# A change to a kernel

A Trainium2 kernel in raw Bass. Each change is traced through the code before it is run; then its result is given, and at the end why.

## The inputs

From the reference program:

~~~python
kernel_name = 'mk_conv_preact_d2_conv_nhwc128_r4_1607e8'
~~~

The reference program's inputs, by name, type and shape:

~~~text
x: float32 [1, 96, 96, 32]
L0_conv_mask: float32 [1, 96, 96]
L0_conv_ln_gamma: float32 [32]
L0_conv_ln_beta: float32 [32]
L0_conv_w_bias: float32 [4, 32]
L0_conv_wq: float32 [4, 32, 32]
L0_conv_wk: float32 [4, 32, 32]
L0_conv_wv: float32 [4, 32, 32]
L0_conv_wg: float32 [4, 32, 32]
L0_conv_bg: float32 [4, 32]
L0_conv_wo: float32 [32, 128]
L0_conv_bo: float32 [32]
L1_conv_mask: float32 [1, 96, 96]
L1_conv_ln_in_w: float32 [32]
L1_conv_ln_in_b: float32 [32]
L1_conv_a_g_w: float32 [32, 32]
L1_conv_a_g_b: float32 [32]
L1_conv_a_p_w: float32 [32, 32]
L1_conv_a_p_b: float32 [32]
L1_conv_b_g_w: float32 [32, 32]
L1_conv_b_g_b: float32 [32]
L1_conv_b_p_w: float32 [32, 32]
L1_conv_b_p_b: float32 [32]
L1_conv_g_w: float32 [32, 32]
L1_conv_g_b: float32 [32]
L1_conv_ln_out_w: float32 [32]
L1_conv_ln_out_b: float32 [32]
L1_conv_z_w: float32 [32, 32]
L1_conv_z_b: float32 [32]
~~~

## The kernel

This version passes the check below. Parts that the changes do not touch are left out, as marked.

~~~python
from contextlib import ExitStack
import concourse.bass as bass
from concourse import mybir
N = 96
C = 32
H = 4
HD = H * C
COPIES = 4
P = 128
TOKENS = N * N
GROUP = 4
BLOCKS = N // GROUP
GN = GROUP * N
# ... lines 14 to 20 stand in the diff
BANK = 512
QUADS = BLOCKS // 4
TRIO = 3
SETS = BLOCKS // TRIO
MASKED = 3
TRI_BANKS = C // GROUP
FIRST_STACK = 4
# ... lines 28 to 31 left out
def triangle_kernel(nc, x, mask0, gamma0, beta0, w_bias, wq, wk, wv, wg, bg, wo, bo,
# ... lines 33 to 40 left out
    with ctx:
        def sb(name, shape, dt=f32):
            return ctx.enter_context(nc.sbuf_tensor(name, shape, dt))
        def sem(name):
            return ctx.enter_context(nc.semaphore(name))
        maps = sb("maps", [N, 3, BLOCKS, GROUP, C])
        xt = maps[:, 0]
        res = sb("res", [N, BLOCKS, GROUP, C])
        work = maps[:, 1]
        square = maps[:, 2]
        gate_sb = sb("gate_sb", [N, BLOCKS, GROUP, C])
        x_stack = sb("x_stack", [P, GROUP, BLOCKS, N], f32r)
        ident = sb("ident", [P, P])
# ... lines 54 to 84 left out
        wv_st = sb("wv_st", [P, HD], f32r)
        wg_st = sb("wg_st", [P, HD], f32r)
# ... lines 87 to 90 left out
        wo_t = sb("wo_t", [HD, C])
        tri_z = sb("tri_z", [P, GROUP, C])
        tri_b = sb("tri_b", [P, PW + C], f32r)
        rows_hi = sb("rows_hi", [2, PW + C], f32r)
        lo_row = sb("lo_row", [2, 1])
        ones_r = sb("ones_r", [P, N], f32r)
# ... lines 97 to 103 stand in the diff
        bias_lo = sb("bias_lo", [P, 2, GROUP, H, N], f32r)
# ... lines 105 to 113 stand in the diff
        SHARED = max(3 * BLOCKS * N, 2 * C * N + BLOCKS * N)
        shared = sb("shared", [P, SHARED])
        x_t = shared[:, 0:BLOCKS * N].rearrange("p (b j) -> p b j", j=N)
        raw_t = x_t
        centered_t = shared[:, BLOCKS * N:2 * BLOCKS * N].rearrange("p (b j) -> p b j", j=N)
        squares_t = shared[:, 2 * BLOCKS * N:3 * BLOCKS * N].rearrange("p (b j) -> p b j", j=N)
        x_parts = shared[:, BLOCKS * N:3 * BLOCKS * N].rearrange("p (t b j) -> p t b j", t=2, j=N)
        ab = shared[0:N, 0:2 * C * N].rearrange("k (i t h) -> k i t h", t=2, h=C)
        zn_t = shared[:, 2 * C * N:2 * C * N + BLOCKS * N].rearrange("p (b j) -> p b j", j=N)
        tn_t = zn_t
        def by_blocks(v):
            return v.rearrange("j b f c -> j (b f c)").rearrange("j (b c f) -> j b c f", c=C, f=GROUP)
        def by_layer(v, layer):
            return v.rearrange("j b f c -> j b c f") if layer else by_blocks(v)
# ... lines 128 to 136 stand in the diff
        wg_wide = w_fourfold[:, (H + 1) * HD:(H + 2) * HD]
        free = g_sb.rearrange("p s f n -> p (s f n)")
        z_const = free[0:N, 0:HD]
        z_centering = free[:, HD:2 * HD]
# ... lines 141 to 163 stand in the diff
        weights_loaded = sem("weights_loaded")
        weights2_loaded = sem("weights2_loaded")
        ident_zeroed = sem("ident_zeroed")
        ident_made = sem("ident_made")
# ... lines 168 to 181 left out
        biased = sem("biased")
# ... lines 183 to 218 left out
        stacked_more = sem("stacked_more")
        bias_mm = sem("bias_mm")
        bias_copied = sem("bias_copied")
        bias_spread = sem("bias_spread")
        bias_ready = sem("bias_ready")
        bias_copy = sem("bias_copy")
        u_done = sem("u_done")
# ... lines 226 to 233 stand in the diff
        max_ready = sem("max_ready")
        exp_done = sem("exp_done")
        rden_ready = sem("rden_ready")
        probs_ready = sem("probs_ready")
        t_done = sem("t_done")
        t_ready = sem("t_ready")
        pv_done = sem("pv_done")
        o_ready = sem("o_ready")
        y_done = sem("y_done")
        y_added = sem("y_added")
# ... lines 244 to 255 left out
            return v.rearrange("(o c) -> o c", o=1)
        def need(eng, s, value):
            if value > 0:
                eng.wait_ge(s, value)
# ... lines 260 to 280 stand in the diff
            return (q + 4 * layer) % 8
        Z_AFTER = 5
# ... lines 283 to 289 stand in the diff
            return banks[GROUP * (n % 2) + f]
        def projections(n, at):
            first = GROUP * (n % 2)
            outs = psum[0:N, first * BANK:(first + GROUP) * BANK].rearrange("p (f x) -> p f x", f=GROUP)[:, :, 0:TRIO * PW]
            return outs.rearrange("p f (b c) -> p f b c", b=TRIO)[:, :, :, at]
        def trio(n):
            return slice(TRIO * n, TRIO * n + TRIO)
        def z_bank(q):
            return banks[4 + q] if q < 4 else banks[q - 2]
        def store(eng, f, quads):
            at = slice(4 * quads[0], 4 * quads[-1] + 4)
            eng.dma_start(out[0, f * BLOCKS:(f + 1) * BLOCKS][at].rearrange("b j c -> j b c"),
                          square[:, at, f, :]).then_inc(stored, 16)
        inverse = tok[:, 3].rearrange("j b f -> j (b f)").rearrange("j (f b) -> j b f", f=GROUP)
        def scale_gates(eng, q):
            at = slice(4 * q, 4 * q + 4)
            return eng.tensor_tensor(gate_sb[:, at], gate_sb[:, at], inverse[:, at].unsqueeze(3).to_broadcast([N, 4, GROUP, C]),
                                     ALU.mult)
        def add_residual(eng, q):
            at = slice(4 * q, 4 * q + 4)
# ... lines 310 to 312 left out
        def _(sp):
            for f in range(GROUP):
                sp.dma_start(xt[:, :, f, :],
                             x[0, f * BLOCKS:(f + 1) * BLOCKS].rearrange("b j c -> j b c")).then_inc(x_loaded[f], 16)
            for n, v in enumerate(norm_rows):
                sp.dma_start(norm_in[n:n + 1, :], row(v)).then_inc(weights_loaded, 16)
            sp.dma_start(mask1_in[:, :], mask1[0]).then_inc(weights2_loaded, 16)
            sp.dma_start(tri_in2[:, :], b_p_w).then_inc(weights2_loaded, 16)
            sp.dma_start(wz_in[:, :], z_w).then_inc(weights2_loaded, 16)
            for n, w in enumerate(tri_weights):
                sp.dma_start(tri_in[n * C:(n + 1) * C, :], w).then_inc(weights2_loaded, 16)
            for n, v in enumerate(tri_biases):
                sp.dma_start(rows_in[:, n * C:(n + 1) * C], row(v).to_broadcast([2, C])).then_inc(weights2_loaded, 16)
            def stack(at, blocks, done):
                for k in range(COPIES):
                    sp.dma_start(x_stack[k:P:COPIES, :, at:at + blocks, :].bitcast(f32).rearrange("c f b j -> c f (b j)"),
                                 x_parts[:, k % 2, at:at + blocks, :].rearrange("p b j -> p (b j)")).then_inc(done, 16)
            sp.wait_ge(mask_split, 3)
            for t in range(2):
                sp.dma_start(mask_flat[t * GROUP:(t + 1) * GROUP], mask_parts[:, t]).then_inc(mask_spread, 16)
            sp.wait_ge(parts_ready, FIRST_STACK // 4)
# ... lines 334 to 340 stand in the diff
                    sp.wait_ge(split_done, g + 1)
# ... lines 342 to 365 stand in the diff
                else:
                    sp.wait_ge(out_more, POOL_QUADS)
                for f in range(GROUP // 2):
                    store(sp, f, quads)
            sp.wait_ge(stored, 16 * len(PIECES) * GROUP)
        @block.gpsimd
        def _(pool):
            pool.memset(ident[:, :], 0.0).then_inc(ident_zeroed, 1)
            pool.wait_ge(ident_zeroed, 1)
            pool.affine_select(out=ident[:, :], in_=ident[:, :], compare_op=ALU.not_equal, fill=1.0,
                               base=0, pattern=[[-1, P]], channel_multiplier=1).then_inc(ident_made, 1)
            pool.wait_ge(mask_loaded, 16)
            pool.tensor_scalar(mask_v[:, :], mask_in[:, :], -1.0, INF, ALU.add, ALU.mult).then_inc(mask_split, 1)
            pool.wait_ge(mask_split, 1)
            pool.tensor_copy(mask_parts[:, 0].bitcast(f32r), mask_v[:, :]).then_inc(mask_split, 1)
            pool.wait_ge(mask_split, 2)
# ... lines 382 to 388 stand in the diff
                pool.wait_ge(zeroed, n + 1)
            pool.wait_ge(weights_loaded, WEIGHT_DMAS)
            for to, w in ((wk_wide, wk_in.rearrange("d h c -> d (h c)")), (wv_wide, wv_in[:, :]), (wg_wide, wg_in[:, :])):
                rows, columns = w.shape
                pool.tensor_copy(to.rearrange("p (c k) -> p c k", k=COPIES),
                                 w.unsqueeze(2).to_broadcast([rows, columns, COPIES])).then_inc(copied_fourfold, 1)
            for f in range(GROUP):
                pool.wait_ge(x_loaded[f], 16)
            for n in range(CHUNKS):
# ... lines 398 to 411 stand in the diff
                pool.wait_ge(gates_ready, 2 * n + 2)
                constant = z_const.rearrange("j (f c) -> j f c", f=GROUP)[:, None, :, :].to_broadcast([N, TRIO, GROUP, C])
                pool.tensor_tensor(product, gate_sb[:, trio(n)], constant, ALU.mult).then_inc(const_gated, 1)
                pool.wait_ge(const_gated, 2 * n + 1)
                pool.tensor_tensor(res[:, trio(n)], res[:, trio(n)], product, ALU.add).then_inc(const_gated, 1)
                pool.wait_ge(const_gated, 2 * n + 2)
            def add_squares():
                for n in range(1, TRI_BANKS - 1):
                    pool.wait_ge(tri_squared, n + 1)
                    need(pool, squares_added, n - 1)
                    pool.tensor_tensor(square_parts, squares[:, 0] if n == 1 else square_parts, squares[:, n],
                                       ALU.add).then_inc(squares_added, 1)
# ... lines 424 to 433 left out
        def _(act):
# ... lines 435 to 442 left out
            act.dma_start(bo_row[:, :], row(bo).to_broadcast([N, C])).then_inc(weights_loaded, 16)
            def raw_copy(q, layer):
                act.wait_ge(raw_transposed, QUADS * layer + q + 1)
                act.activation(raw_t[:, 4 * q:4 * q + 4].rearrange("p b j -> p (b j)"),
                               banks[raw_bank(q, layer)][:, 0:GN], ACT.Copy,
                               accum_out=stat[:, q:q + 1]).then_inc(raw_copied, 1)
            def load_table(n, function):
                act.activation(table[:, n:n + 1], ident[0:1, 0:1], function)
            def norm_front(layer):
# ... lines 452 to 456 left out
                act.activation(squares_t, raw_t, ACT.Square, bias=stat[:, QUADS + 1:QUADS + 2],
                               accum_out=stat[:, QUADS + 2:QUADS + 3]).then_inc(chan_squared, 1)
# ... lines 459 to 463 left out
                for q in range(QUADS):
                    act.wait_ge(d_done, QUADS * layer + q + 1)
                    act.activation(work[:, 4 * q:4 * q + 4].rearrange("j b f c -> j (b f c)"),
                                   banks[q][0:N, :], ACT.Square).then_inc(d_squared, 1)
                    if not layer and q < GROUP:
                        second_diagonals(q)
                if layer:
                    act.wait_ge(z_prep_mm, 1)
                    act.activation(z_centered, bank_w[:, 0:HD], ACT.Copy)
                    act.activation(z_const, bank_w[0:N, HD:2 * HD], ACT.Copy).then_inc(z_prep_copied, 1)
                act.wait_ge(var_ready, 2 * layer + 2)
                act.activation(tok[:, 2], tok[:, 1], ACT.Sqrt).then_inc(root_ready, 1)
            def first_weights():
                act.wait_ge(weights_loaded, WEIGHT_DMAS)
                act.activation(wq_in[:, :, :], wq_in[:, :, :], ACT.Copy, scale=float(C) ** -0.5).then_inc(wq_scaled, 1)
                act.activation(w_wide[0:H], wb_in[:, :].unsqueeze(2).to_broadcast([H, C, GROUP]), ACT.Copy)
                act.activation(norm_wide[:, :, :], norm_in[:, :].unsqueeze(2).to_broadcast([6, C, GROUP]),
                               ACT.Copy).then_inc(widened, 1)
            def first_copies():
                act.wait_ge(prep_mm, 1)
                act.activation(w_all[:, :], bank_w[:, 0:W_ALL], ACT.Copy).then_inc(prep_copied, 1)
                act.wait_ge(weights2_loaded, WEIGHT2_DMAS)
                act.activation(w_wide2, wz_in[:, :].unsqueeze(2).to_broadcast([C, C, GROUP]),
                               ACT.Copy).then_inc(widened, 1)
            def second_diagonals(f):
# ... lines 489 to 491 left out
                if f == GROUP - 1:
                    act.activation(mask1_t[:, :], bank_w[0:N, C:C + N], ACT.Copy).then_inc(prep2_copied, 1)
# ... lines 494 to 496 left out
            load_table(1, ACT.Exp)
            act.wait_ge(tri_stack_mm, 1)
            act.wait_ge(stacks_made, 3)
            act.activation(w_all[:, 0:PW + 2], bank_w[:, 0:PW + 2], ACT.Copy).then_inc(tri_stack_copied, 1)
            act.wait_ge(consts_made, CONSTS)
            act.wait_ge(prep_copied, 1)
            for f in range(GROUP):
                act.activation(wb_diag[:, :, f], w_all[:, 3 * HD:3 * HD + H], ACT.Copy, scale=members[:, f:f + 1])
            act.activation(gb[:, :], w_all[:, 3 * HD + H:3 * HD + H + 6], ACT.Copy).then_inc(scales_ready, 1)
            act.wait_ge(scales_ready, 1)
            for b in range(QUADS + BIAS_AFTER):
                if b < QUADS:
                    act.wait_ge(transposed, b + 1)
                    act.activation(x_t[:, 4 * b:4 * b + 4, :].rearrange("p b j -> p (b j)"), banks[6 + b % 2][:, 0:GN],
                                   ACT.Identity, scale=gb[:, 0:1], bias=gb[:, 1:2]).then_inc(x_t_ready, 1)
                if b >= BIAS_AFTER:
                    q = b - BIAS_AFTER
# ... lines 514 to 553 stand in the diff
            def zn_copy(q):
                act.wait_ge(transposed, QUADS + q + 1)
                act.activation(zn_t[:, 4 * q:4 * q + 4, :].rearrange("p b j -> p (b j)"), banks[6 + q % 2][:, 0:GN],
                               ACT.Identity, scale=w_all[:, PW:PW + 1], bias=w_all[:, PW + 1:PW + 2]).then_inc(zn_ready, 1)
            for q in range(QUADS):
                zn_copy(q)
            for n in range(SETS):
                act.wait_ge(values_masked, n + 1)
                need(act, ab_ready, n - 1)
                act.activation(gates_ab[:, n % 2], projections(n, slice(0, VALUES * C)), ACT.Sigmoid).then_inc(gates_ready, 1)
                act.activation(gate_sb[:, trio(n)].rearrange("j b f c -> j f b c"),
                               projections(n, slice(VALUES * C, GATES * C)), ACT.Sigmoid).then_inc(gates_ready, 1)
            load_table(4, ACT.Sqrt)
            for b in range(TRI_BANKS):
                act.wait_ge(deviated, b + 1)
                act.activation(squares[:, b], deviations[:, b], ACT.Square).then_inc(tri_squared, 1)
                act.activation(tri_t[:, :, b * GROUP:(b + 1) * GROUP, :].rearrange("p b h f -> p h f b"),
                               banks[4 + b % 4][0:N, 0:GN].rearrange("p (h f b) -> p h f b", h=GROUP, f=GROUP),
                               ACT.Copy).then_inc(tri_copied, 1)
            for q in range(QUADS):
                act.wait_ge(block_t, q + 1)
                act.activation(tn_t[:, 4 * q:4 * q + 4, :].rearrange("p b j -> p (b j)"), banks[q % 4][:, 0:GN],
                               ACT.Copy).then_inc(tn_ready, 1)
# ... lines 577 to 593 left out
        def _(dve):
# ... lines 595 to 606 left out
            dve.tensor_reduce(members[:, :], ident[:, :].rearrange("p (c f) -> p f c", f=GROUP), AX.X,
                              ALU.add).then_inc(consts_made, 1)
# ... lines 609 to 620 left out
            def norm_front(src, layer):
# ... lines 622 to 644 left out
                for q in range(QUADS):
                    at = slice(4 * q, 4 * q + 4)
# ... lines 647 to 651 left out
                for q in range(QUADS):
                    at = slice(4 * q, 4 * q + 4)
# ... lines 654 to 667 left out
            def z_preparation():
# ... lines 669 to 672 left out
                dve.tensor_copy(beta_wide, gb[:, 5:6].to_broadcast([P, N])).then_inc(z_prepared, 1)
# ... lines 674 to 684 left out
            def gate_z(q):
                at = slice(4 * q, 4 * q + 4)
# ... lines 687 to 692 left out
            def tri_statistics():
                for n in range(TRI_BANKS):
                    dve.wait_ge(tri_done, n + 1)
                    scores = banks[4 + n % 4][0:N, 0:GN].rearrange("j (h i) -> j h i", h=GROUP)
                    if n == 0:
                        link(dve.tensor_copy(pivot, scores[:, 0]))
                    dve.tensor_tensor(deviations[:, n], scores, pivot[:, None, :].to_broadcast([N, GROUP, N]),
                                      ALU.subtract).then_inc(deviated, 1)
# ... lines 701 to 708 left out
                link(dve.tensor_tensor(square_parts, square_parts, squares[:, TRI_BANKS - 1], ALU.add))
                link(dve.tensor_reduce(square_total, square_parts.rearrange("j h i -> j i h"), AX.X, ALU.add))
                link(dve.tensor_tensor(square_total, square_total, mean_square, ALU.add))
                dve.tensor_scalar(tok[:, 1].rearrange("j b f -> j (b f)"), square_total, 1.0 / C, EPS,
                                  ALU.mult, ALU.add).then_inc(var_ready, 1)
                gate_z(0).then_inc(z_gated, 1)
                dve.wait_ge(root_ready, 5)
                dve.reciprocal(tok[:, 3], tok[:, 2]).then_inc(root_inverted, 1)
                dve.wait_ge(root_inverted, 1)
            norm_front(xt, 0)
            for b in range(QUADS):
                at = slice(4 * b, 4 * b + 4)
                dve.wait_ge(x_t_ready, b + 1)
                link(dve.tensor_copy(x_parts[:, 0, at, :].bitcast(f32r), x_t[:, at, :]))
                dve.tensor_tensor(x_parts[:, 1, at, :].bitcast(f32r), x_t[:, at, :], x_parts[:, 0, at, :],
                                  ALU.subtract).then_inc(parts_ready, 1)
# ... lines 725 to 736 stand in the diff
            dve.tensor_tensor(bias_lo[0:N, 0, 0], pair_bias[:, :, :], bias_hi[0:N].bitcast(f32),
                              ALU.subtract).then_inc(bias_ready, 1)
# ... lines 739 to 787 stand in the diff
            mask_rows = mask1_t[:, :].rearrange("p (f b) -> p f b", f=GROUP)
            def mask_values(n):
                dve.wait_ge(proj_done, n + 1)
                need(dve, ab_ready, n + 1 - MASKED)
                dve.tensor_tensor(masked[n % MASKED], projections(n, slice(GATES * C, PW)),
                                  mask_rows[:, :, trio(n)].unsqueeze(3).to_broadcast([N, GROUP, TRIO, VALUES * C]),
                                  ALU.mult).then_inc(values_masked, 1)
            mask_values(0)
            for n in range(SETS):
# ... lines 797 to 800 left out
                dve.tensor_tensor(ab.rearrange("k (f b) t h -> k f b (t h)", f=GROUP)[:, :, trio(n)],
                                  masked[n % MASKED], gates_ab[:, n % 2], ALU.mult).then_inc(ab_ready, 1)
# ... lines 803 to 812 left out
        def _(pe):
# ... lines 814 to 816 left out
            def to_groups(at, w, moving):
                for f in range(GROUP):
                    mm = pe.matmul(bank_w[f * C:(f + 1) * C, at], w, moving, start=True, stop=True)
# ... lines 820 to 822 left out
            def raw_transposes(src, q, layer):
                for n in range(4):
                    mm = pe.transpose(banks[raw_bank(q, layer)][:, n * N:(n + 1) * N],
                                      src[:, 4 * q + n].rearrange("j f c -> j (f c)"), ident[0:N, 0:N])
                mm.then_inc(raw_transposed, 1)
            def norm_front(src, layer):
# ... lines 829 to 841 left out
                for q in range(QUADS):
                    for n in range(4):
                        mm = pe.matmul(banks[q][0:N, n * HD:(n + 1) * HD], centered_t[:, 4 * q + n, :],
# ... lines 845 to 853 left out
            def block_transposes(q, layer, read):
# ... lines 855 to 858 left out
                for n in range(4):
                    src = (square[:, 4 * q + n].rearrange("p f c -> p (f c)") if layer else
                           by_blocks(square)[:, 4 * q + n].rearrange("p c f -> p (c f)"))
                    mm = pe.transpose(banks[6 + q % 2][:, n * N:(n + 1) * N], src, ident[0:N, 0:N])
                mm.then_inc(transposed, 1)
            def first_weights():
# ... lines 865 to 874 left out
                pe.transpose(bank_w[:, 3 * HD + H + 6:W_ALL], wo_in[:, :], ident[0:C, 0:C]).then_inc(prep_mm, 1)
            def second_weights():
# ... lines 877 to 879 left out
                pe.transpose(bank_w[0:N, C:C + N], mask1_in[:, :], ident[0:N, 0:N]).then_inc(prep2_mm, 1)
# ... lines 881 to 885 left out
            to_groups(slice(0, HD), tri_in[:, :], ident[:, :])
            to_groups(slice(HD, PW), tri_in2[:, :], ident[0:C, 0:C])
            to_groups(slice(PW, PW + 2), norm_in[:, :], ident[0:6, 2:4]).then_inc(tri_stack_mm, 1)
            pe.wait_ge(tri_stack_copied, 1)
            for b in range(QUADS + BIAS_AFTER - 1):
# ... lines 891 to 893 left out
                if q >= 0:
# ... lines 895 to 897 left out
                    pe.matmul(banks[q][0:GROUP * H, 0:GN], wb_diag[:, :, :].rearrange("p h f -> p (h f)"),
                              x_t[:, 4 * q:4 * q + 4, :].rearrange("p b j -> p (b j)"),
                              start=True, stop=True).then_inc(bias_mm, 1)
# ... lines 901 to 976 stand in the diff
            pe.wait_ge(stacked_first, 16 * COPIES)
# ... lines 978 to 989 stand in the diff
                need(pe, gates_ready, 2 * (n - 1))
                for f in range(GROUP):
                    pe.matmul(projection_bank(n, f)[0:N, 0:TRIO * PW], ones_r[:, :],
                              tri_b[:, None, 0:PW].to_broadcast([P, TRIO, PW]), start=True, stop=False)
                for b in range(TRIO):
                    for f in range(GROUP):
                        at = slice(f * C, (f + 1) * C)
                        mm = pe.matmul(projection_bank(n, f)[0:N, b * PW:(b + 1) * PW], zn_t[at, TRIO * n + b, :],
                                       w_all[at, 0:PW], start=False, stop=b == TRIO - 1)
                mm.then_inc(proj_done, 1)
# ... lines 1000 to 1008 left out
            for b in range(TRI_BANKS):
                need(pe, tri_copied, b - 3)
                for n in range(GROUP):
                    h = b * GROUP + n
                    mm = pe.matmul(banks[4 + b % 4][0:N, n * N:(n + 1) * N], ab[:, :, 1, h], ab[:, :, 0, h],
                                   start=True, stop=True)
                mm.then_inc(tri_done, 1)
            pe.wait_ge(tri_copied, TRI_BANKS)
            for q in range(QUADS + Z_AFTER):
                if q < QUADS:
                    need(pe, tn_ready, q - 3)
                    for n in range(4):
                        mm = pe.transpose(banks[q % 4][:, n * N:(n + 1) * N],
                                          tri_t[:, 4 * q + n].rearrange("p c f -> p (c f)"), ident[0:N, 0:N])
                    mm.then_inc(block_t, 1)
                z = q - Z_AFTER
                if z >= 0:
                    pe.wait_ge(tn_ready, z + 1)
                    for n in range(4):
                        mm = pe.matmul(z_bank(z)[0:N, n * HD:(n + 1) * HD], tn_t[:, 4 * z + n, :], z_centered,
                                       start=True, stop=True)
                    mm.then_inc(z_done, 1)
# ... lines 1031 to 1050 left out
~~~

## The check

Each version is built for the chip and then run in the instruction-level simulator with its race detector on. The run must end, and the outputs must be finite and agree with the reference within bounds. A version can fail by a data race, a semaphore race, a deadlock, NaN or inf, wrong values, a read of memory that it has not written, or a refusal by the build. The simulator fills memory that was never written with NaN and refuses most reads of bytes that still belong to an earlier tile. The race detector takes semaphore waits and drains, with what follows from them, as order. Queue order serves between TensorE's matmuls and transposes, except in the row-tile case below; on another engine it does not order a compute instruction's write after an earlier compute instruction's read, whatever the distance. It also counts as data races, when nothing orders them, two engines on one PSUM bank and 32-partition quadrant, reads included; two matmuls from different row tiles of one tiling mode into one bank and quadrant; and two Pool instructions in which different Q7 cores both read or both write the same 16 partitions, the cores being counted from each operand's start partition. A wait on an engine's compute instruction covers its earlier compute instructions. Most reads of SBUF or PSUM bytes last written under another tensor's name are refused, padding included.

## Change 1, to the kernel above

~~~diff
--- before.py
+++ after.py
@@ -14,7 +14,9 @@
 CHUNKS = 4
 CB = BLOCKS // CHUNKS
 BODY = 8
-SLOTS = 4
+PAIRS = N // 2
+SLOTS = 3
+U_SLOTS = 3
 GATES = 3
 VALUES = 2
 PW = (GATES + VALUES) * C
@@ -97,7 +99,8 @@
         stat = sb("stat", [P, QUADS + 6])
         tok = sb("tok", [N, 4, BLOCKS, GROUP])
         masked_more = sb("masked_more", [N, H * HD * 3 // 2])
-        u_split = sb("u_split", [P, 2, 2, GN], f32r)
+        u_split = sb("u_split", [P, U_SLOTS, 2, GN], f32r)
+        u_full = sb("u_full", [P, GN])
         u_st = sb("u_st", [P, 2, H, GROUP, N], f32r)
         pair_bias = sb("pair_bias", [N, H, N])
         bias_hi = sb("bias_hi", [P, H, N], f32r)
@@ -105,9 +108,7 @@
         neg_max = sb("neg_max", [N, BODY, H])
         den = sb("den", [N, BODY, H])
         rden = sb("rden", [N, BODY, H])
-        probs = sb("probs", [N, SLOTS, H, N])
-        probs_t = sb("probs_t", [P, 2, H, N])
-        v_sb = sb("v_sb", [P, 2, GROUP, HD])
+        turned = sb("turned", [P, 2, 2, BANK])
         g_sb = sb("g_sb", [HD, 2, GROUP, N])
         o_sb = sb("o_sb", [HD, 2, GROUP, N])
         w_wide2 = g_sb.rearrange("p s f n -> p (s f n)")[0:C, 0:C * GROUP].rearrange("p (c f) -> p c f", f=GROUP)
@@ -128,9 +129,11 @@
         tri_t = by_blocks(xt)
         deviations, squares = (v.rearrange("j b f c -> j (b f c)").rearrange("j (n h i) -> j n h i", n=TRI_BANKS, h=GROUP)
                                for v in (work, square))
-        sum_parts, square_parts = probs[:, 0], probs[:, 1]
-        pivot = probs[:, 2, 0]
-        moments = probs[:, 3]
+        probs = work.rearrange("j b f c -> j (b f c)")[:, 0:SLOTS * 2 * H * N].rearrange(
+            "j (s r h k) -> j s r h k", s=SLOTS, r=2, h=H)
+        spare = turned[0:N].rearrange("j s r x -> j (s r x)")
+        sum_parts, square_parts, moments = (spare[:, t * GN:(t + 1) * GN].rearrange("j (h i) -> j h i", h=H) for t in range(3))
+        pivot = spare[:, 3 * GN:3 * GN + N]
         w_fourfold = o_sb.rearrange("p s f n -> p (s f n)")
         wk_wide = w_fourfold[0:C, 0:H * HD]
         wv_wide = w_fourfold[:, H * HD:(H + 1) * HD]
@@ -141,23 +144,23 @@
         z_scaled = free[:, 2 * HD:3 * HD]
         z_centered = free[:, 3 * HD:4 * HD]
         beta_wide = free[:, 4 * HD:4 * HD + N]
-        gate_const = v_sb[0:N].rearrange("j s i c -> j s (i c)").rearrange("j s (b f c) -> j s b f c", f=GROUP, c=C)
+        gate_const = u_split[0:N, 0:2].bitcast(f32).rearrange("j s t n -> j s (t n)")[:, :, 0:GROUP * HD].rearrange(
+            "j s (b f c) -> j s b f c", f=GROUP, c=C)
         mask_flat = gate_sb[C:C + 2 * GROUP].rearrange("p b f c -> p (b f c)")[:, 0:BLOCKS * N].rearrange(
             "p (b n) -> p b n", n=N)
         masked = [v.rearrange("j (f b c) -> j f b c", f=GROUP, b=TRIO)
-                  for v in (masked_more[:, :], probs_t[0:N].rearrange("j s h q -> j (s h q)"),
+                  for v in (masked_more[:, :], work.rearrange("j b f c -> j (b f c)")[:, 0:2 * GN],
                             o_sb[0:N].rearrange("j s f n -> j (s f n)"))]
-        gates_ab = probs.rearrange("j s h k -> j (s h k)").rearrange("j (s f b c) -> j s f b c", s=2, f=GROUP, b=TRIO)
+        gates_ab = spare[:, 0:4 * GN].rearrange("j (s f b c) -> j s f b c", s=2, f=GROUP, b=TRIO)
         bias_t = gate_sb[0:GROUP * H].rearrange("p b f c -> p (b f c)")[:, 0:BLOCKS * N].rearrange(
             "p (b j) -> p b j", j=N)
         psum = ctx.enter_context(nc.psum_tensor("psum", [P, 8 * BANK], f32))
         banks = [psum[:, n * BANK:(n + 1) * BANK] for n in range(8)]
         bank_ug = banks[0]
-        bank_v = banks[1]
+        bank_o = banks[1]
         bank_w = banks[7]
         bank_stat = banks[6]
-        bank_t = banks[2]
-        bank_o = banks[3]
+        bank_t = banks[2:4]
         bank_s = banks[4:8]
         x_loaded = [sem(f"x_loaded{f}") for f in range(GROUP)]
         mask_loaded = sem("mask_loaded")
@@ -226,8 +229,7 @@
         u_hi = sem("u_hi")
         u_lo = sem("u_lo")
         staged = [sem(f"staged{n}") for n in range(2)]
-        v_done = sem("v_done")
-        v_ready = sem("v_ready")
+        u_copied = sem("u_copied")
         g_done = sem("g_done")
         g_ready = sem("g_ready")
         scores_done = sem("scores_done")
@@ -260,21 +262,15 @@
         tri_weights = [a_g_w, b_g_w, g_w, a_p_w]
         tri_biases = [a_g_b, b_g_b, g_b, a_p_b, b_p_b, z_b]
         norm_rows = [gamma0, beta0, ln_in_w, ln_in_b, ln_out_w, ln_out_b]
-        S_AHEAD, T_BEHIND, PV_BEHIND = 2, 3, 4
-        U_AHEAD = 3
-        Y_AFTER = 2 * GROUP + 1
-        STEPS = N - GROUP + Y_AFTER + 2
-        def live(r, m):
-            return 0 <= BODY * r + m < N
-        def group(r, m):
-            return r * (BODY // GROUP) + m // GROUP
-        def par(m):
-            return (m // GROUP) % 2
-        def uses(r, m):
-            return r + m // BODY + 1
-        def run_steps(step):
-            for s in range(STEPS):
-                step(s // BODY, s % BODY)
+        T_BEHIND, PV_BEHIND = 2, 3
+        U_EARLY = 3
+        U_BEFORE = 5
+        O_AFTER, Y_AFTER = 4, 6
+        STEPS = 2 * (BLOCKS - 1) + Y_AFTER + 1
+        def live(k):
+            return 0 <= k < PAIRS
+        def uses(g):
+            return g // 2 + 1
         BIAS_AFTER = 3
         RAW_EARLY = 4
         def raw_bank(q, layer):
@@ -283,7 +279,7 @@
         W_ALL = 3 * HD + H + 6 + C
         CONSTS = 4
         STAGED = 5
-        ZEROED = 4
+        ZEROED = 3
         WEIGHT_DMAS = 16 * (8 + len(norm_rows))
         WEIGHT2_DMAS = 16 * (3 + len(tri_weights) + len(tri_biases))
         def projection_bank(n, f):
@@ -334,7 +330,8 @@
             stack(0, 1, stacked)
             stack(1, FIRST_STACK - 1, stacked_first)
             sp.wait_ge(zeroed, ZEROED)
-            def stage(g, p):
+            def stage(g):
+                p = g % 2
                 sp.dma_start(bias_lo[N:N + 2, p].bitcast(f32),
                              mask_flat[:, g:g + 1, :].to_broadcast([2 * GROUP, H, N])).then_inc(staged[p], 16)
                 for t, split_done in enumerate((u_hi, u_lo)):
@@ -342,24 +339,21 @@
                     for k in (2 * t, 2 * t + 1):
                         sp.dma_start(
                             u_st[k:P:COPIES, p].bitcast(f32).rearrange("c h f k -> c h (f k)"),
-                            u_split[:, p, t].bitcast(f32)).then_inc(staged[p], 16)
-            def step_sp(r, m):
-                if m % GROUP or not live(r, m + GROUP):
-                    return
-                g = group(r, m) + 1
-                need(sp, scores_done, GROUP * (g - 1))
-                stage(g, par(m + GROUP))
-                if m == 0 and live(r, BODY + GROUP * (FIRST_STACK - 2)):
-                    need(sp, stacked_more, 16 * COPIES * r)
-                    stack(2 * r + FIRST_STACK, 2, stacked_more)
+                            u_split[:, g % U_SLOTS, t].bitcast(f32)).then_inc(staged[p], 16)
             sp.wait_ge(stacked, 16 * COPIES)
             sp.wait_ge(mask_spread, 32)
-            stage(0, 0)
+            stage(0)
             sp.wait_ge(bias_copied, QUADS)
             for h in range(H):
                 sp.dma_start(pair_bias[:, h, :], bias_t[h * GROUP:(h + 1) * GROUP]).then_inc(bias_spread, 16)
             sp.wait_ge(parts_ready, QUADS)
-            run_steps(step_sp)
+            for g in range(1, BLOCKS):
+                need(sp, scores_done, GROUP * (g - 1))
+                stage(g)
+                at = g - 1 + FIRST_STACK
+                if g % 2 and at < BLOCKS:
+                    need(sp, stacked_more, 16 * COPIES * (g // 2))
+                    stack(at, 2, stacked_more)
             for n, quads in enumerate(PIECES):
                 if quads[0]:
                     sp.wait_ge(out_ready, quads[-1] + 1 - POOL_QUADS)
@@ -382,7 +376,7 @@
             pool.tensor_tensor(mask_parts[:, 1].bitcast(f32r), mask_v[:, :], mask_parts[:, 0],
                                ALU.subtract).then_inc(mask_split, 1)
             pool.wait_ge(ident_made, 1)
-            zeros = (probs_t[N:P, :, :, :], v_sb[N:P, :, :, :], bias_hi[N:P, :, :].bitcast(f32),
+            zeros = (turned[N:P, :, :, :], bias_hi[N:P, :, :].bitcast(f32),
                      bias_lo[N:P, :, :, :, :].bitcast(f32))
             for n, at in enumerate(zeros):
                 pool.memset(at, 0.0).then_inc(zeroed, 1)
@@ -398,14 +392,23 @@
                 rows = slice(n * CB, (n + 1) * CB)
                 pool.tensor_tensor(res[:, rows], xt[:, rows], bo_row[:, None, None, :].to_broadcast([N, CB, GROUP, C]),
                                    ALU.add).then_inc(biased, 1)
-            def normalise(r, m):
-                if not live(r, m):
-                    return
-                pool.wait_ge(rden_ready, BODY * r + m + 1)
-                pool.tensor_tensor(probs[:, m % SLOTS], probs[:, m % SLOTS],
-                                   rden[:, m, :].unsqueeze(2).to_broadcast([N, H, N]),
-                                   ALU.mult).then_inc(probs_ready, 1)
-            run_steps(normalise)
+            def step_pool(k):
+                if live(k - 1):
+                    at = probs[:, (k - 1) % SLOTS]
+                    rows = slice(2 * (k - 1) % BODY, 2 * (k - 1) % BODY + 2)
+                    pool.wait_ge(rden_ready, k)
+                    pool.tensor_tensor(at, at, rden[:, rows, :].unsqueeze(3).to_broadcast([N, 2, H, N]),
+                                       ALU.mult).then_inc(probs_ready, 1)
+                g = (k + U_BEFORE) // 2
+                if k % 2 and U_EARLY <= g < BLOCKS:
+                    pool.wait_ge(u_copied, g - U_EARLY + 1)
+                    pool.wait_ge(staged[(g - U_SLOTS) % 2], 16 * STAGED * uses(g - U_SLOTS))
+                    pool.tensor_copy(u_split[:, g % U_SLOTS, 0], u_full[:, :]).then_inc(u_hi, 1)
+                    pool.wait_ge(u_hi, g + 1)
+                    pool.tensor_tensor(u_split[:, g % U_SLOTS, 1], u_full[:, :], u_split[:, g % U_SLOTS, 0].bitcast(f32),
+                                       ALU.subtract).then_inc(u_lo, 1)
+            for k in range(STEPS):
+                step_pool(k)
             pool.wait_ge(z_prep_copied, 1)
             for n in range(SETS):
                 product = gate_const[:, n % 2, 0:TRIO]
@@ -514,40 +517,38 @@
                     act.wait_ge(bias_mm, q + 1)
                     act.activation(bias_t[:, 4 * q:4 * q + 4, :].rearrange("p b j -> p (b j)"),
                                    banks[q][0:GROUP * H, 0:GN], ACT.Copy).then_inc(bias_copied, 1)
-            def high_part(g, p):
+            def high_part(g):
                 act.wait_ge(u_done, g + 1)
-                act.activation(u_split[:, p, 0], bank_ug[:, 0:GN], ACT.Copy).then_inc(u_hi, 1)
-            def step_act(r, m):
-                if not live(r, m):
-                    if BODY * r + m - N < RAW_EARLY:
-                        raw_copy(BODY * r + m - N, 1)
-                    return
-                s = BODY * r + m
-                act.wait_ge(max_ready, s + 1)
-                need(act, t_done, s + 1 - SLOTS)
-                for h in range(H):
-                    e = act.activation(probs[:, m % SLOTS, h], bank_s[m % 4][0:N, h * N:(h + 1) * N],
-                                       ACT.Exp, bias=neg_max[:, m, h:h + 1], accum_out=den[:, m, h:h + 1])
-                e.then_inc(exp_done, 1)
-                if m % GROUP == 3 and live(r, m + U_AHEAD * GROUP):
-                    act.wait_ge(staged[par(m + GROUP)], 16 * STAGED * uses(r, m + GROUP))
-                    high_part(group(r, m) + U_AHEAD, par(m + GROUP))
-                if m % GROUP == 1:
-                    gate_of(group(r, m), par(m))
+                act.activation(u_split[:, g, 0], bank_ug[:, 0:GN], ACT.Copy).then_inc(u_hi, 1)
+            def step_act(k):
+                if live(k):
+                    act.wait_ge(max_ready, k + 1)
+                    need(act, t_done, k + 1 - SLOTS)
+                    for n in range(2):
+                        r = 2 * k + n
+                        for h in range(H):
+                            e = act.activation(probs[:, k % SLOTS, n, h], bank_s[r % 4][0:N, h * N:(h + 1) * N], ACT.Exp,
+                                               bias=neg_max[:, r % BODY, h:h + 1], accum_out=den[:, r % BODY, h:h + 1])
+                        e.then_inc(exp_done, 1)
+                if k % 2 == 0 and 0 <= k // 2 - 1 < BLOCKS:
+                    gate_of(k // 2 - 1, (k // 2 - 1) % 2)
+                for q in (2 * (k - PAIRS), 2 * (k - PAIRS) + 1):
+                    if 0 <= q < RAW_EARLY:
+                        raw_copy(q, 1)
             def gate_of(g, p):
                 act.wait_ge(g_done, g + 1)
                 act.activation(g_sb[:, p].rearrange("p i q -> p (i q)"), bank_ug[:, 0:GN], ACT.Tanh,
                                scale=0.5, bias=bg_half[:, 0:1]).then_inc(g_ready, 1)
-            high_part(0, 0)
+            high_part(0)
             act.activation(bg_half[:, :], bg_col[:, :], ACT.Copy, scale=0.5)
             act.activation(wo_t[:, :], w_all[:, 3 * HD + H + 6:W_ALL], ACT.Copy, scale=0.5)
-            high_part(1, 1)
+            high_part(1)
             act.wait_ge(bias_ready, 1)
             act.activation(bias_lo[0:N, 1], bias_lo[0:N, 0, 0:1].bitcast(f32).to_broadcast([N, GROUP, H, N]),
                            ACT.Copy).then_inc(bias_copy, 1)
-            act.wait_ge(staged[0], 16 * STAGED)
-            high_part(2, 0)
-            run_steps(step_act)
+            high_part(2)
+            for k in range(STEPS):
+                step_act(k)
             load_table(2, ACT.Sqrt)
             norm_front(1)
             load_table(3, ACT.Sigmoid)
@@ -725,12 +726,12 @@
             dve.wait_ge(weights2_loaded, WEIGHT2_DMAS)
             link(dve.tensor_copy(rows_hi[:, :], rows_in[:, :]))
             split(tri_b[0:2, :], rows_hi[:, :], rows_in[:, :], lo_row[:, 0:1]).then_inc(rows_split, 1)
-            def low_part(g, p):
+            def low_part(g):
                 dve.wait_ge(u_hi, g + 1)
-                dve.tensor_tensor(u_split[:, p, 1], bank_ug[:, 0:GN], u_split[:, p, 0].bitcast(f32),
+                dve.tensor_tensor(u_split[:, g, 1], bank_ug[:, 0:GN], u_split[:, g, 0].bitcast(f32),
                                   ALU.subtract).then_inc(u_lo, 1)
-            low_part(0, 0)
-            low_part(1, 1)
+            low_part(0)
+            low_part(1)
             dve.wait_ge(bias_spread, 16 * H)
             dve.wait_ge(zeroed, ZEROED)
             link(dve.tensor_copy(bias_hi[0:N], pair_bias[:, :, :]))
@@ -739,49 +740,48 @@
             dve.wait_ge(bias_ready, 1)
             dve.tensor_copy(bias_lo[0:N, 0, 1:GROUP],
                             bias_lo[0:N, 0, 0:1].bitcast(f32).to_broadcast([N, GROUP - 1, H, N])).then_inc(bias_ready, 1)
-            def minus_max(r, m):
-                dve.wait_ge(scores_done, BODY * r + m + 1)
-                dve.tensor_reduce(neg_max[:, m % BODY, :],
-                                  bank_s[m % 4][0:N, 0:H * N].rearrange("p (h k) -> p h k", h=H),
+            def rows_of(k):
+                return slice(2 * k % BODY, 2 * k % BODY + 2)
+            def minus_max(k):
+                first = 4 + 2 * k % 4
+                scores = psum[0:N, first * BANK:(first + 2) * BANK].rearrange("p (r x) -> p r x", r=2)[:, :, 0:H * N]
+                dve.wait_ge(scores_done, 2 * k + 2)
+                dve.tensor_reduce(neg_max[:, rows_of(k), :], scores.rearrange("p r (h k) -> p r h k", h=H),
                                   AX.X, ALU.max, negate=True).then_inc(max_ready, 1)
-            def step_dve(r, m):
-                s = BODY * r + m
-                n = m % GROUP
-                if live(r, m + 1):
-                    minus_max(r, m + 1)
-                if n == 0 and live(r, m + 2 * GROUP):
-                    low_part(group(r, m) + 2, par(m))
-                if n == 1 and live(r, m):
-                    g = group(r, m)
-                    dve.wait_ge(v_done, g + 1)
-                    need(dve, pv_done, GROUP * g - GROUP)
-                    dve.tensor_copy(v_sb[0:N, par(m)].rearrange("p i c -> p (i c)"),
-                                    bank_v[0:N, :]).then_inc(v_ready, 1)
-                if n == 2 and live(r, m - 1 - Y_AFTER):
-                    g = group(r, m - 1 - Y_AFTER)
-                    dve.wait_ge(y_done, g + 1)
-                    dve.wait_ge(g_ready, min(g + 3, BLOCKS))
+            def step_dve(k):
+                if live(k + 1):
+                    minus_max(k + 1)
+                if live(k - 1):
+                    dve.wait_ge(exp_done, 2 * k)
+                    dve.reciprocal(rden[:, rows_of(k - 1), :], den[:, rows_of(k - 1), :]).then_inc(rden_ready, 1)
+                j = k - T_BEHIND
+                if live(j):
+                    dve.wait_ge(t_done, j + 1)
+                    need(dve, pv_done, j - 1)
+                    dve.tensor_copy(turned[0:N, j % 2].rearrange("p r x -> p (r x)"),
+                                    psum[0:N, 2 * BANK:4 * BANK]).then_inc(t_ready, 1)
+                g = (k + U_BEFORE) // 2
+                if k % 2 and U_EARLY <= g < BLOCKS:
+                    dve.wait_ge(u_done, g + 1)
+                    dve.wait_ge(u_lo, g)
+                    dve.tensor_copy(u_full[:, :], bank_ug[:, 0:GN]).then_inc(u_copied, 1)
+                y, g = (k - Y_AFTER) // 2, (k - O_AFTER) // 2
+                if k % 2 == 0 and 0 <= y < BLOCKS:
+                    dve.wait_ge(y_done, y + 1)
+                if k % 2 == 0 and 0 <= g < BLOCKS:
+                    dve.wait_ge(pv_done, 2 * g + 2)
+                    dve.wait_ge(g_ready, g + 1)
+                    dve.scalar_tensor_tensor(o_sb[:, g % 2].rearrange("p i q -> p (i q)"),
+                                             g_sb[:, g % 2].rearrange("p i q -> p (i q)"), 1.0, bank_o[:, 0:GN],
+                                             ALU.add, ALU.mult).then_inc(o_ready, 1)
+                if k % 2 == 0 and 0 <= y < BLOCKS:
                     dve.wait_ge(biased, CHUNKS)
-                    rows = res[:, g:g + 1].rearrange("p b f c -> p (b f c)")
-                    dve.tensor_tensor(rows, bank_ug[0:N, GN:BANK], rows, ALU.add).then_inc(y_added, 1)
-                if live(r, m - T_BEHIND):
-                    dve.wait_ge(t_done, s - T_BEHIND + 1)
-                    need(dve, pv_done, s - T_BEHIND - 1)
-                    dve.tensor_copy(probs_t[0:N, (m - T_BEHIND) % 2].rearrange("p h q -> p (h q)"),
-                                    bank_t[0:N, 0:H * N]).then_inc(t_ready, 1)
-                if live(r, m - 1):
-                    dve.wait_ge(exp_done, s)
-                    at = (m - 1) % BODY
-                    dve.reciprocal(rden[:, at, :], den[:, at, :]).then_inc(rden_ready, 1)
-                if n == 3 and live(r, m - GROUP):
-                    g, p = group(r, m - GROUP), par(m - GROUP)
-                    dve.wait_ge(pv_done, GROUP * g + GROUP)
-                    dve.wait_ge(g_ready, g + 1)
-                    dve.scalar_tensor_tensor(o_sb[:, p].rearrange("p i q -> p (i q)"),
-                                             g_sb[:, p].rearrange("p i q -> p (i q)"), 1.0, bank_o[:, 0:GN],
-                                             ALU.add, ALU.mult).then_inc(o_ready, 1)
-            minus_max(0, 0)
-            run_steps(step_dve)
+                    rows = res[:, y:y + 1].rearrange("p b f c -> p (b f c)")
+                    dve.tensor_tensor(rows, bank_o[0:N, GN:BANK], rows, ALU.add).then_inc(y_added, 1)
+            low_part(2)
+            minus_max(0)
+            for k in range(STEPS):
+                step_dve(k)
             dve.wait_ge(y_added, BLOCKS)
             norm_front(res, 1)
             dve.wait_ge(prep2_copied, 1)
@@ -901,76 +901,71 @@
             def x_block(g):
                 return x_stack[:, :, g:g + 1, :].rearrange("p f b j -> p f (b j)")
             def u_projection(g):
-                need(pe, u_lo, g)
-                need(pe, g_ready, g - 2)
+                need(pe, u_lo, min(g, U_EARLY))
+                need(pe, u_copied, g - U_EARLY)
+                need(pe, g_ready, g - U_EARLY)
                 pe.matmul(bank_ug[:, 0:GN], wa_st[:, :], x_block(g), start=True, stop=True).then_inc(u_done, 1)
-            def scores_of(r, m):
-                g, p, i = group(r, m), par(m), m % GROUP
+            def scores_of(r):
+                g, i = r // GROUP, r % GROUP
+                p = g % 2
                 if i == 0:
-                    pe.wait_ge(staged[p], 16 * STAGED * uses(r, m))
-                need(pe, exp_done, BODY * r + m - 3)
-                scores = bank_s[m % 4][0:N, 0:H * N]
+                    pe.wait_ge(staged[p], 16 * STAGED * uses(g))
+                need(pe, exp_done, r - 3)
+                scores = bank_s[r % 4][0:N, 0:H * N]
                 pe.matmul(scores, x_stack[:, i, g, :], u_st[:, p, :, i, :], start=True, stop=False)
                 pe.matmul(scores, ident_r[:, :], bias_hi[:, :, :].rearrange("p h k -> p (h k)"),
                           start=False, stop=False)
                 pe.matmul(scores, ident_r[:, :], bias_lo[:, p, i].rearrange("p h k -> p (h k)"),
                           start=False, stop=True).then_inc(scores_done, 1)
-            def step_pe(r, m):
-                s = BODY * r + m
-                n = m % GROUP
-                if live(r, m + S_AHEAD):
-                    scores_of(r, m + S_AHEAD)
-                if N <= s < N + RAW_EARLY:
-                    pe.wait_ge(exp_done, s - 3)
-                    pe.wait_ge(y_added, 4 * (s - N) + 4)
-                    raw_transposes(res, s - N, 1)
-                if n == 0 and live(r, m):
-                    g, p = group(r, m), par(m)
-                    need(pe, v_ready, g)
+            def step_pe(k):
+                for r in (2 * k + 2, 2 * k + 3):
+                    if r < N:
+                        scores_of(r)
+                    elif r < N + RAW_EARLY:
+                        pe.wait_ge(exp_done, r - 3)
+                        pe.wait_ge(y_added, 4 * (r - N) + 4)
+                        raw_transposes(res, r - N, 1)
+                g = (k + U_BEFORE) // 2
+                if k % 2 and U_EARLY <= g < BLOCKS:
+                    if g >= FIRST_STACK:
+                        pe.wait_ge(stacked_more, 16 * COPIES * ((g - FIRST_STACK) // 2 + 1))
+                    u_projection(g)
+                g = k // 2 - 1
+                if k % 2 == 0 and 0 <= g < BLOCKS:
+                    need(pe, u_copied, min(g + 1, BLOCKS - U_EARLY))
+                    need(pe, g_ready, g)
+                    pe.matmul(bank_ug[:, 0:GN], wg_st[:, :], x_block(g), start=True, stop=True).then_inc(g_done, 1)
+                j = k - T_BEHIND
+                if live(j):
+                    need(pe, t_ready, j)
+                    for n in range(2):
+                        g, i = (2 * j + n) // GROUP, (2 * j + n) % GROUP
+                        pe.matmul(bank_t[n][0:N, GN:BANK], x_stack[:, i, g, :], wv_st[:, :], start=True, stop=True)
+                    pe.wait_ge(probs_ready, j + 1)
+                    for n in range(2):
+                        for h in range(H):
+                            mm = pe.transpose(bank_t[n][0:N, h * N:(h + 1) * N], probs[:, j % SLOTS, n, h, :], ident[0:N, 0:N])
+                    mm.then_inc(t_done, 1)
+                j = k - PV_BEHIND
+                if live(j):
+                    pe.wait_ge(t_ready, j + 1)
+                    if j % 2 == 0:
+                        need(pe, o_ready, j // 2)
+                        need(pe, y_added, j // 2 - 1)
+                    for n in range(2):
+                        i = (2 * j + n) % GROUP
+                        for h in range(H):
+                            mm = pe.matmul(bank_o[h * C:(h + 1) * C, i * N:(i + 1) * N],
+                                           turned[:, j % 2, n, GN + h * C:GN + (h + 1) * C],
+                                           turned[:, j % 2, n, h * N:(h + 1) * N], start=True, stop=True)
+                    mm.then_inc(pv_done, 1)
+                y = (k - Y_AFTER) // 2
+                if k % 2 == 0 and 0 <= y < BLOCKS:
+                    pe.wait_ge(o_ready, y + 1)
                     for i in range(GROUP):
-                        mm = pe.matmul(bank_v[0:N, i * HD:(i + 1) * HD], x_stack[:, i, g, :], wv_st[:, :],
-                                       start=True, stop=True)
-                    mm.then_inc(v_done, 1)
-                if n == 1 and live(r, m - Y_AFTER):
-                    g, p = group(r, m - Y_AFTER), par(m - Y_AFTER)
-                    pe.wait_ge(o_ready, g + 1)
-                    pe.wait_ge(u_lo, min(g + 5, BLOCKS))
-                    pe.wait_ge(g_ready, min(g + 2, BLOCKS))
-                    need(pe, y_added, g)
-                    for i in range(GROUP):
-                        mm = pe.matmul(bank_ug[0:N, GN + i * C:GN + (i + 1) * C], o_sb[:, p, i, :], wo_t[:, :],
+                        mm = pe.matmul(bank_o[0:N, GN + i * C:GN + (i + 1) * C], o_sb[:, y % 2, i, :], wo_t[:, :],
                                        start=True, stop=True)
                     mm.then_inc(y_done, 1)
-                if n == 1 and live(r, m):
-                    g = group(r, m)
-                    pe.wait_ge(u_lo, min(g + 3, BLOCKS))
-                    need(pe, g_ready, g)
-                    pe.matmul(bank_ug[:, 0:GN], wg_st[:, :], x_block(g), start=True, stop=True).then_inc(g_done, 1)
-                if n == 3 and live(r, m + U_AHEAD * GROUP):
-                    if m > GROUP:
-                        pe.wait_ge(stacked_more, 16 * COPIES * (r + 1))
-                    if live(r, m - 2 - Y_AFTER):
-                        pe.wait_ge(y_added, group(r, m - 2 - Y_AFTER) + 1)
-                    u_projection(group(r, m) + U_AHEAD)
-                if live(r, m - T_BEHIND):
-                    pe.wait_ge(probs_ready, s - T_BEHIND + 1)
-                    need(pe, t_ready, s - T_BEHIND)
-                    for h in range(H):
-                        mm = pe.transpose(bank_t[0:N, h * N:(h + 1) * N], probs[:, (m - T_BEHIND) % SLOTS, h, :],
-                                          ident[0:N, 0:N])
-                    mm.then_inc(t_done, 1)
-                if live(r, m - PV_BEHIND):
-                    j = m - PV_BEHIND
-                    g, p, i = group(r, j), par(j), j % GROUP
-                    pe.wait_ge(t_ready, s - PV_BEHIND + 1)
-                    if i == 0:
-                        pe.wait_ge(v_ready, g + 1)
-                        need(pe, o_ready, g)
-                    for h in range(H):
-                        mm = pe.matmul(bank_o[h * C:(h + 1) * C, i * N:(i + 1) * N],
-                                       v_sb[:, p, i, h * C:(h + 1) * C], probs_t[:, j % 2, h, :],
-                                       start=True, stop=True)
-                    mm.then_inc(pv_done, 1)
             pe.wait_ge(stacked, 16 * COPIES)
             pe.wait_ge(stacks_made, 3)
             u_projection(0)
@@ -978,12 +973,13 @@
             u_projection(1)
             pe.wait_ge(zeroed, ZEROED)
             pe.wait_ge(bias_ready, 1)
-            scores_of(0, 0)
+            scores_of(0)
             pe.wait_ge(bias_ready, 2)
-            scores_of(0, 1)
+            scores_of(1)
             u_projection(2)
             pe.wait_ge(bias_copy, 1)
-            run_steps(step_pe)
+            for k in range(STEPS):
+                step_pe(k)
             pe.wait_ge(y_added, BLOCKS)
             norm_front(res, 1)
             def project(n):
~~~

### Trace

1. The hunks in order.
- Constants: SLOTS 4 to 3, PAIRS = 48, U_SLOTS = 3.
- Buffers: `u_split` gets 3 slots and `u_full` is new. `probs`, `probs_t` and `v_sb` go, and `turned` [P,2,2,512] comes.
- Views: `probs` lies in `work`; the sums, `pivot` and `gates_ab` lie in `turned`; `gate_const` lies in `u_split`; `masked[1]` lies in `work`.
- PSUM: `bank_o` is bank 1, `bank_t` is banks 2-3, `bank_v` is gone.
- Semaphores: `u_copied` replaces `v_done` and `v_ready`.
- Schedule: steps go by pairs of rows, with ZEROED = 3.
- SP: `stage(g)` uses `g % 3` in `u_split` and `g % 2` in `u_st`.
- Pool: three memsets, pairwise normalising, and the u split from `u_full`.
- ACT, DVE and PE: new step functions. V goes next to the transposed probabilities in `bank_t`, and y goes to `bank_o[.., GN:BANK]`.

2. Sizes. `probs` takes 3*2*4*96 = 2304 of the 24*4*32 = 3072 elements of `work`. `turned` holds 2048 per partition; `gates_ab` takes 1536 and `pivot` ends at 1248. `masked[1]` needs 4*3*64 = 768 = 2*GN. `gate_const` takes 512 of 768 per slot. Removed: 6144+3072+4096 = 13312 bytes per partition. Added: 8192+3072+1536 = 12800. SBUF use shrinks by 512 bytes, so space is no issue.

3. Zero rows. PV contracts over 128 partitions of `turned`. Does anyone write rows 96-127? `turned[N:P, :, :, :]` is memset as the first of three entries, and PE runs `pe.wait_ge(zeroed, ZEROED)` with 3 before the loop. The DVE copy fills rows 0-95 with 1024 elements from banks 2 and 3; 384 transposed plus 128 V columns fill each bank. Every byte is written.

4. Staging. Pool rewrites slot g%3 after `pool.wait_ge(staged[(g - U_SLOTS) % 2], 16 * STAGED * uses(g - U_SLOTS))`. Can `stage(g-1)`, of the same parity, supply part of that count? It is issued after `scores_done` 4*(g-2), hence after the scores of group g-3, which waited for that full count. For g = 3 the wait is staged[0] >= 80, and stage(2) follows the scores of group 0. No mix is possible. Before `u_st[p]` is overwritten, `scores_done` 4*(g-1) covers group g-2.

5. `bank_ug`. u(3) runs at k = 1, G(0) at k = 2, u(4) at k = 3. G(0) waits for `u_copied` 1, the copy of u(3). u(4) waits for `u_copied` 1 and `g_ready` 1. Middle trip g = 10: u(10) at k = 15 waits for `g_ready` 7, and G(6) at k = 14 was the last gate projection. At the end, `min(g + 1, BLOCKS - U_EARLY)` caps the wait at 21, which equals the 21 copies made. `u_full` is rewritten only after `dve.wait_ge(u_lo, g)`, so Pool has finished with the previous group.

6. Scores, probabilities and `bank_t`. scores(r) waits for `exp_done` r-3, the row four earlier. Pair k of `probs` waits for `t_done` k-2, the pair three earlier. V and the transposes of pair j wait for `t_ready` j, so DVE has left both banks. `turned[:, j % 2]` waits for `pv_done` j-1. At k = 0, DVE's `minus_max(1)` needs `scores_done` 4, and PE issues rows 2 and 3 with waits for `exp_done` 0 and 0, so nothing circular appears at the start.

7. `bank_o` now has two PE writers (PV at columns 0:384, y at 384:512) and two DVE readers. Is each y write ordered after the read of the previous y? PE writes y(y) at k = 2y+6 after only `pe.wait_ge(o_ready, y + 1)`. DVE gives `o_ready` y+1 at step 2y+4, and in the same step only afterwards issues `dve.tensor_tensor(rows, bank_o[0:N, GN:BANK], rows, ALU.add)` for group y-1. So `o_ready` does not cover that add. What covers it in a middle trip is PV of pair 2y+2 at k = 2y+5: `need(pe, y_added, j // 2 - 1)` gives y_added >= y. For y = 10, pair 22 at k = 25 waits for y_added 10, which includes group 9. That closes the middle trips.

8. Last trip, y = 23, k = 52. The covering PV would be pair 48 at k = 51, but `live(48)` is false because PAIRS = 48, so the wait for y_added 23 is never issued. The last PE wait on this semaphore in PV is for pair 46 at k = 49, with value 22, covering groups 0-21. The raw transposes wait at k = 47 and 48 for at most `4 * (99 - 96) + 4` = 16. At k = 51, `r` is 104, u and T are not live, and nothing is issued. At k = 52 only `pe.wait_ge(o_ready, 24)` stands before four matmuls into `bank_o[0:N, GN + i * C:...]`.

9. DVE at k = 50 has y = 22 and g = 23. It waits for `y_done` 23, then `pv_done` 48 and `g_ready` 24, issues the gate product with `o_ready` reaching 24, waits for `biased`, and then reads `bank_o[0:N, 384:512]` for y(22). PE is released as that `o_ready` lands, and nothing makes it wait for the read. PE's y(23) write and DVE's read of y(22) touch the same bytes of bank 1. The page "PSUM — Partial Sum Buffer" states that a TensorE write and a VectorE access to one bank and quadrant at the same time is a collision, with no arbitration. The later `pe.wait_ge(y_added, BLOCKS)` stands behind the matmuls. Finding: an unordered write after read.

10. Remaining reuse. `o_sb[g % 2]` is rewritten after `y_done` g, so y(g-2) has been consumed. `g_sb` of group g follows G(g) at k = 2g+2, after PV 2g-2 waited for `o_ready` g-1, so its old slot is free. `masked[1]` and `deviations` in `work` are separated by `tri_done`, which follows the completed `ab` products. Parts of the norm code are left out, but they do not stand between the instructions of step 9.

11. The two accesses of step 9 lack an order on every schedule, since no chain of waits joins them. No build limit, cycle or unwritten read shows up before it in the printed lines. The forecast is a data race in `bank_o` at the last y projection, between PE's matmuls for group 23 and DVE's addition for group 22.

Verdict before the run: it fails with a data race (chance of passing: 4 in 100).

### Result

The version failed with a data race.

~~~text
PsumBankConflict: PSUM bank conflict (core 0): PE WRITE(psum) and the earlier DVE READ(psum) both use PSUM bank 1, partitions 0-31, and nothing orders them: the earlier instruction is DVE instruction #270 and engine PE is only synchronized with DVE instructions through #269.
Prior Instruction I-2080 : DVE TensorTensor wait:S[biased]>=4 out=[dt.float32@res_set+2816:[[3072, 96], [1, 128]]] in=[dt.float32@psum_set+896:[[4096, 96], [1, 128]], dt.float32@res_set+2816:[[3072, 96], [1, 128]]] op=AluOpType.add  update:S[y_added]++1
Current Instruction I-4170 :  PE Matmult wait:S[o_ready]>=24 out=[dt.float32@psum_set+896:[[4096, 96], [1, 32]]] in=[dt.float32@wo_t_set:[[32, 128], [1, 32]], dt.float32@o_sb_set+384:[[768, 128], [1, 96]]] start_tensor_calc=True stop_tensor_calc=True tile_size=(128, 128) tile_position=(0, 0) 
~~~

## Trying a fix

Steps 8 and 9 found this fault: PE I-4170, released by `o_ready` >= 24, writes bank 1 while DVE #270, I-2080, reads it; PE knows DVE only through #269. The y projection itself must wait for the previous group's `y_added`, since no later PV supplies it.

~~~diff
--- before.py
+++ after.py
@@ -963,4 +963,5 @@
                 if k % 2 == 0 and 0 <= y < BLOCKS:
                     pe.wait_ge(o_ready, y + 1)
+                    need(pe, y_added, y)
                     for i in range(GROUP):
                         mm = pe.matmul(bank_o[0:N, GN + i * C:GN + (i + 1) * C], o_sb[:, y % 2, i, :], wo_t[:, :],
~~~

For y = 23 the new wait asks for `y_added` 23, the increment of I-2080, so the matmuls follow the read. DVE gives that count at step 50 and needs nothing from PE's step 52, so no cycle arises; earlier trips already hold the count through PV. The remaining risk is a fault in the second norm or triangle phase, where `work`, `turned` and `u_split` have new uses and some lines are left out. Chance of passing: 85 in 100.

The patched version passed the check.

The run confirms that the added wait clears the reported conflict and that no further fault stood behind it under the checker; the patched version was not run on a chip. The patch cures the fault. It takes back no part of the change except the removal of the wait for `y_added` before the output projection. It gives up only the overlap of the last y projection with the add of group 22, since in earlier trips the PV block already asked for the same count.

## Why change 1 failed

The deciding rule is in the Trainium skill's PSUM page: a TensorE write and a VectorE read of one bank and quadrant need an order. A wait on `o_ready` covers the instruction that raises it and earlier ones of that engine, not the add issued after it.

Before the change, `need(pe, y_added, g)` stood directly before the output projection and protected every trip, the last included. On a chip this is harmful, since the hardware does not arbitrate and a colliding read mostly returns wrong data; not run there.

The trace in hindsight. Steps 7 to 9 decided it, and they hold. One number is false, in step 6: "waits for `exp_done` 0 and 0". With `need(pe, exp_done, r - 3)`, rows 2 and 3 give -1 and 0; both issue no wait, so the conclusion stands. Step 10's claim that `tri_done` follows the completed `ab` products rested on unseen lines, since the printed code of the PE does not show its wait for them. The pass of the patched version, which differs by one line, settles under the checker the open doubts about staging, `bank_ug`, `turned` and the views in `work`.

To carry over. When the reuse of a buffer in a pipelined loop is ordered only by a wait inside another stage, run the last trips by hand and check that this stage is still live before the final write.
